# A change to a kernel

A Trainium2 kernel in raw Bass. Each change is traced through the code before it is run; then its result is given, and at the end why.

## The inputs

The reference program's inputs, by name, type and shape:

~~~text
x: float32 [4, 512, 512]
ctx_1024: float32 [4, 512, 256]
L0_xattn_Wq: float32 [128, 256]
L0_xattn_bq: float32 [128]
L0_xattn_Wk: float32 [128, 256]
L0_xattn_bk: float32 [128]
L0_ffn_ln1_w: float32 [512]
L0_ffn_ln2_w: float32 [512]
L0_ffn_wq: float32 [512, 2048]
L0_ffn_wk: float32 [512, 2048]
L0_ffn_wv: float32 [512, 2048]
L0_ffn_wo: float32 [2048, 512]
L0_ffn_gate_w: float32 [16, 512]
L0_ffn_eg_w: float32 [16, 352, 512]
L0_ffn_eu_w: float32 [16, 352, 512]
L0_ffn_ed_w: float32 [16, 512, 352]
L0_ffn_sg_w: float32 [704, 512]
L0_ffn_su_w: float32 [704, 512]
L0_ffn_sd_w: float32 [512, 704]
~~~

## The kernel

This version passes the check below. Parts that the changes do not touch are left out, as marked.

~~~python
from contextlib import ExitStack
import concourse.bass as bass
from concourse import mybir
F32 = mybir.dt.float32
F32R = mybir.dt.float32r
BF16 = mybir.dt.bfloat16
I32 = mybir.dt.int32
U32 = mybir.dt.uint32
ALU = mybir.AluOpType
ACT = mybir.ActivationFunctionType
AX = mybir.AxisListType
P = 128
NB = 4
S = 512
D = 512
DC = D // P
C = 256
CC = C // P
ST = S // P
T = NB * S
TT = T // P
H = 16
HD = 128
HP = H // 2
E = 16
TOPK = 6
I = 352
NSH = 2
NE = E + NSH
IT = [(0, 128), (128, 128), (256, 96)]
BT = 256
NBLOCKS = (T * TOPK + E * (BT - 1)) // BT // 2 * 2 + 2
SLOTS = NBLOCKS * BT
# ... lines 34 to 37 left out
ONE = 1
def matmul3(nc, out, lhs, rhs, start, stop):
    nc.tensor.matmul(out, lhs[0], rhs[0], start=start, stop=False)
    nc.tensor.matmul(out, lhs[0], rhs[1], start=False, stop=False)
    return nc.tensor.matmul(out, lhs[1], rhs[0], start=False, stop=stop)
# ... lines 43 to 48 left out
def constants(nc, sem, ident, ident16, causal, neg_half, eps):
    made = sem("const_made")
    with nc.Block() as block:
        @block.gpsimd
        def _(pool):
# ... lines 54 to 56 left out
            nc.gpsimd.memset(eps[:, 0, :], LN_EPS).then_inc(made, 1)
            nc.gpsimd.memset(eps[:, 1, :], RMS_EPS).then_inc(made, 1)
            pool.wait_ge(made, 5)
            nc.gpsimd.affine_select(out=ident[:], in_=ident[:], compare_op=ALU.not_equal, fill=1.0, base=0,
                                    pattern=[[-1, P]], channel_multiplier=1).then_inc(made, 1)
            nc.gpsimd.affine_select(out=causal[:], in_=causal[:], compare_op=ALU.is_ge, fill=MASKED, base=0,
# ... lines 63 to 76 stand in the diff
        xT = [sb(f"xT_{s}", [P, ST, S], F32R) for s in ("hi", "lo")]
        aT = [w[:, 0:ST * S].rearrange("p (j m) -> p j m", j=ST) for w in space]
        prob = sb("prob1", [P, ST, S])
        norm = sb("norm1", [P, ST, S])
# ... lines 81 to 88 left out
        rinv = sb("rinv1", [P, ST])
        ps_qk, ps_e = ps[0:2], ps[2:4] + ps[0:2]
# ... lines 91 to 97 stand in the diff
        pe_t, act_t, dve_t = sem("pe_t1"), sem("act_t1"), sem("dve_t1")
        pe_e, dve_max, act_exp = sem("pe_e1"), sem("dve_max1"), sem("act_exp1")
        dve_ri, act_nrm = sem("dve_ri1"), sem("act_nrm")
        pe_m, dve_x1 = sem("pe_m"), sem("dve_x1")
        pool_s1, act_hs, dve_h = sem("pool_s1"), sem("act_hs"), sem("dve_h1")
        x_tile = lambda n: 3 * ST * n - ST if n else 0
        h_tile = lambda n: 3 * ST * (n + 1) - (ST if n == NB - 1 else 0)
        a_tile = lambda n: 3 * ST * n + ST
        block = ctx.enter_context(nc.Block())
# ... lines 107 to 120 stand in the diff
                if n + 2 < NB:
                    sp.wait_ge(spilled[u], 16)
                    sp.wait_ge(act_hs, ST * (n + 1))
                    sp.dma_start(X[u][:], x[n + 2]).then_inc(ld_x[u], 16)
# ... lines 125 to 127 left out
        def _(pool):
            done = [0]
            def step(out, a, b, op):
                done[0] += 1
                nc.gpsimd.tensor_tensor(out, a, b, op).then_inc(pool_c, 1)
                pool.wait_ge(pool_c, done[0])
            def deviation(k, ready):
# ... lines 135 to 138 left out
                nc.gpsimd.tensor_tensor(shift[:, k, :], shift[:, k, :], rstd[:, k, :], ALU.mult).then_inc(ready, 1)
            def of_x(n):
                pool.wait_ge(dve_mv, ST * (n + 1))
                deviation(0, pool_x)
# ... lines 143 to 149 stand in the diff
                    low_feat(n + 1)
# ... lines 151 to 158 left out
        def _(pe):
            def transposed(src, i, k):
                if k >= ST:
                    pe.wait_ge(dve_t, k - ST + 1)
                for j in range(ST):
                    last = nc.tensor.transpose(ps_t[i][:, j * P:(j + 1) * P], src[:, i, j * P:(j + 1) * P], ident[:])
                last.then_inc(pe_t, 1)
            def normed_rows(n):
                for i in range(ST):
                    pe.wait_ge(dve_h, ST * n + i + 1)
# ... lines 169 to 176 stand in the diff
                        last = matmul3(nc, ps_qk[m][:], [w[:, m, c, :] for w in w_s], [f[:, c, :] for f in feat_s],
                                       c == 0, c == CC - 1)
                    last.then_inc(pe_qk, 1)
# ... lines 180 to 202 left out
        def _(act):
# ... lines 204 to 218 left out
            def normed_x1(n):
                act.wait_ge(pool_s1, n + 1)
                for i in range(ST):
                    nc.scalar.activation(HS[:, (ST * n + i) * D:(ST * n + i + 1) * D], X[n % 2][:, i, :], ACT.Identity,
                                         bias=shift[:, 1, i:i + 1], scale=rstd[:, 1, i:i + 1]).then_inc(act_hs, 1)
# ... lines 224 to 230 stand in the diff
            high_feat(0)
# ... lines 232 to 258 left out
        def _(dve):
# ... lines 260 to 270 left out
            def normed(n, i):
                row = slice((ST * n + i) * D, (ST * n + i + 1) * D)
                dve.wait_ge(act_hs, ST * n + i + 1)
                nc.vector.scalar_tensor_tensor(out=norm[:, i, :], in0=HS[:, row], scalar=rms[:, i:i + 1],
                                               in1=ln1b[:], op0=ALU.mult, op1=ALU.mult).then_inc(dve_h, 1)
            def low_of_rows(n):
                for i in range(ST):
                    w = slice((ST * n + i) * P, (ST * n + i + 1) * P)
                    low_of_tile(hT[1][:, :, w], hT[0][:, :, w], i, h_tile(n) + i)
            dve.wait_ge(ld_w, 16)
# ... lines 281 to 286 stand in the diff
                    dve.wait_ge(act_qk, 2 * n + m + 1)
                    nc.vector.scalar_tensor_tensor(out=qkT[1][:, m, :], in0=ps_qk[m][:], scalar=bias[:, m:m + 1],
                                                   in1=qkT[0][:, m, :].bitcast(F32), op0=ALU.add,
                                                   op1=ALU.subtract).then_inc(dve_qk, 1)
# ... lines 291 to 309 left out
                for i in range(ST):
# ... lines 311 to 313 left out
                    nc.vector.bn_stats(st6[:, 1, i, :], X[n % 2][:, i, :]).then_inc(dve_st1, 1)
# ... lines 315 to 317 left out
            dve.wait_ge(pool_x1, NB)
# ... lines 319 to 331 stand in the diff
        v_s = [sb(f"v_{s}", [P, TT, 2 * HD], F32R) for s in ("hi", "lo")]
        qkT = [sb(f"qkT_{s}", [P, 2, S], F32R) for s in ("hi", "lo")]
        prob = [sb(f"prob_{i}", [P, (i + 1) * P]) for i in range(ST)]
        pT = [w[:, 0:ST * S].rearrange("p (j t) -> p j t", j=ST) for w in space]
# ... lines 336 to 339 left out
        zero = sb("zero", [P, 1])
        ps_t, ps_p, ps_w = ps[2:4], ps[4:6], ps[6:8] + ps[2:4]
        ps_s = [ps_p[1], ps_p[0], ps[1], ps[0]]
        TILES = list(reversed(range(ST)))
        ps_o = ps_t[0]
# ... lines 345 to 351 stand in the diff
        pe_s, dve_max, act_exp = count("pe_s"), count("dve_max"), count("act_exp")
# ... lines 353 to 359 stand in the diff
        block = ctx.enter_context(nc.Block())
        @block.sync
# ... lines 362 to 393 stand in the diff
                    if job == 0:
                        pool.wait_ge(pe_qk, ONE + 2 * STEPS * g)
                    elif job == 1:
# ... lines 397 to 403 left out
        def _(pe):
            def project(hh, b, m, c):
                last = matmul3(nc, ps_p[m][:], [w[:, m, c, :] for w in wqk_s[hh]],
                               [h[:, c, b * S:(b + 1) * S] for h in hT], c == 0, c == DC - 1)
                if c == DC - 1:
                    last.then_inc(pe_qk, 1)
            def output(s, i, n):
# ... lines 411 to 423 stand in the diff
                    else:
                        pe.wait_ge(dve_v, ONE + VG * g + v - 1)
                    for k in range(2):
                        for c in range(DC):
                            last = matmul3(nc, ps_p[v % 2][:, k * 2 * HD:(k + 1) * 2 * HD],
# ... lines 429 to 431 left out
                for s in range(STEPS):
# ... lines 433 to 436 left out
                    for i in TILES:
# ... lines 438 to 440 left out
                                [k[:, 1, 0:width[i]] for k in qkT], True, False)
# ... lines 442 to 455 stand in the diff
                    for k, i in enumerate(TILES):
# ... lines 457 to 460 left out
                        for j in range(i + 1):
                            last = nc.tensor.transpose(ps_t[k % 2][:, j * P:(j + 1) * P], prob[i][:, j * P:(j + 1) * P], ident[:])
# ... lines 463 to 466 left out
                    for j in range(ST):
# ... lines 468 to 475 left out
                        last = nc.tensor.matmul(o, v_hi, p_lo, start=False, stop=j == ST - 1)
                    last.then_inc(pe_o, 1)
# ... lines 478 to 481 left out
        def _(act):
# ... lines 483 to 489 stand in the diff
                for v in range(VG):
                    act.wait_ge(pe_v, ONE + VG * g + v + 1)
                    nc.scalar.copy(v_s[0][:, 2 * v:2 * v + 2, :],
# ... lines 493 to 498 stand in the diff
                                             bias=negmax[:, s % 2, i:i + 1],
                                             accum_out=rsum[:, s % 2, i:i + 1]).then_inc(act_exp, 1)
                    high_qk(0, 2 * n + 3)
                    for k, i in enumerate(TILES):
# ... lines 503 to 509 left out
        def _(dve):
# ... lines 511 to 515 left out
            def add_output(s, n):
                dve.wait_ge(dve_ri, ONE + n)
                dve.wait_ge(dve_acc, ONE + ST * n)
                for i in range(ST):
                    tile = (s - 1) % NB * ST + i
                    dve.wait_ge(pe_w, ONE + ST * n + i + 1)
# ... lines 522 to 528 stand in the diff
                for v in range(VG):
                    dve.wait_ge(act_v, ONE + VG * g + v + 1)
                    nc.vector.tensor_tensor(v_s[1][:, 2 * v:2 * v + 2, :], ps_p[v % 2][:].rearrange("p (k n) -> p k n", k=2),
# ... lines 532 to 537 stand in the diff
                                                ALU.max, negate=True).then_inc(dve_max, 1)
# ... lines 539 to 552 left out
def normed_again(nc, sem, ps, ident, neg_half, eps, HS, hT, logits, rows, pad_rows, ln2, gateT, spill, space, wgu0):
    NG = TT // ST
    GU = 2 * DC * I
    PIECE = GU // NG
    with ExitStack() as ctx:
        sb = lambda name, shape, dt=F32: ctx.enter_context(nc.sbuf_tensor(name, shape, dt))
# ... lines 559 to 561 left out
        gate_s = [sb(f"gate_{s}", [P, DC, P], F32R) for s in ("hi", "lo")]
# ... lines 563 to 569 left out
        w_raw = sb("w_raw3", [P, GU])
        w_s = space
# ... lines 572 to 574 left out
        pool_z, act_g, dve_g, act_w, pool_w = sem("pool_z"), sem("act_g"), sem("dve_g"), sem("act_w3"), sem("pool_w3")
        dve_st, dve_mv, pool_c, pool_r = sem("dve_st3"), sem("dve_mv3"), sem("pool_c3"), sem("pool_r3")
        dve_h, pe_t, act_t, dve_t = sem("dve_h3"), sem("pe_t3"), sem("act_t3"), sem("dve_t3")
# ... lines 578 to 602 left out
            def step(out, a, b, op):
                done[0] += 1
                nc.gpsimd.tensor_tensor(out, a, b, op).then_inc(pool_c, 1)
                pool.wait_ge(pool_c, done[0])
# ... lines 607 to 710 left out
def shared_expert(nc, sem, ps, ident, HS, hT, logits, token_of, weight_of, expert_of, first_wgu,
# ... lines 712 to 714 left out
    JOBS, POOL_JOBS = 6, 3
    NI = len(IT)
    wgu = all_wgu[E:NE]
    with ExitStack() as ctx:
        sb = lambda name, shape, dt=F32: ctx.enter_context(nc.sbuf_tensor(name, shape, dt))
        raw = sb("wx_raw", [P, NI * D])
        wgu_s = [first_wgu, [sb(f"wgu_1{s}", [P, 2, DC, I], F32R) for s in ("hi", "lo")]]
        wdn_s = [sb(f"wdn_{s}", [P, NI, D], F32R) for s in ("hi", "lo")]
        hh = [[sb(f"hh_{k}{s}", [P, NI, S], F32R) for s in ("hi", "lo")] for k in range(2)]
        silu = sb("silu", [P, S])
        prod = sb("prod", [P, S])
# ... lines 726 to 731 left out
        before = sb("before", [P, P], BF16)
# ... lines 733 to 747 left out
        ps_g, ps_u, ps_d, ps_r, ps_c = ps[0:2], ps[2:4], ps[4:6], ps[6], ps[7]
        ld_w, pool_hi, pool_lo, pool_0 = sem("ld_w4"), sem("pool_hi4"), sem("pool_lo4"), sem("pool_04")
        pe_g, pe_u, act_s, dve_p, act_h, dve_h = (sem(k) for k in ("pe_g", "pe_u", "act_s", "dve_p", "act_h4", "dve_h4"))
        pe_d, dve_acc, stored = sem("pe_d"), sem("dve_acc4"), sem("stored")
        dve_r, dve_c, act_e, pe_r = sem("dve_r"), sem("dve_c"), sem("act_e"), sem("pe_r")
        pool_f, ld_f, scattered, ld_t, pe_tt, dve_tt = (sem(k) for k in ("pool_f", "ld_f4", "scattered", "ld_t", "pe_tt", "dve_tt"))
# ... lines 754 to 759 left out
            def load(src):
                sp.dma_start(raw[:, 0:src.shape[-1]], src).then_inc(ld_w, 16)
# ... lines 762 to 820 left out
            def down(n):
                if n == 0:
                    pe.wait_ge(pool_lo, 1)
                elif n == NBLK:
                    pe.wait_ge(dve_late, 1)
                pe.wait_ge(dve_h, NI * (n + 1))
                for i in range(ST):
                    if ST * n + i >= 2:
                        pe.wait_ge(dve_acc, ST * n + i - 1)
                    for c, (_, w) in enumerate(IT):
                        last = matmul3(nc, ps_d[i % 2][:], [h[0:w, c, i * P:(i + 1) * P] for h in hh[n % 2]],
                                       [x[0:w, c, :] for x in wdn_s], c == 0, c == NI - 1)
                    last.then_inc(pe_d, 1)
# ... lines 834 to 883 left out
            def step(ins):
                done[0] += 1
                ins.then_inc(dve_c, 1)
                dve.wait_ge(dve_c, done[0])
# ... lines 888 to 988 left out
def add_down(nc, dve, n, HS, ps_d, pe_d, dve_acc, NBLK):
    if n:
        dve.wait_ge(dve_acc, ST * n)
    for i in range(ST):
# ... lines 993 to 995 left out
        nc.vector.tensor_tensor(hs, ps_d[i % 2][:], hs, ALU.add).then_inc(dve_acc, 1)
def routed_experts(nc, sem, ps, ident, token_of, weight_of, expert_of, rows, first_wgu, wgu, wdn, out):
    NI = len(IT)
    HALVES = BT // P
# ... lines 1000 to 1005 stand in the diff
        counters, count = counting(sem)
        gu_raw = [sb(f"gu_raw{q}", [P, GU]) for q in range(2)]
        dn_raw = [sb(f"dn_raw{q}", [P, DN]) for q in range(2)]
        gu_s = [first_wgu, [sb(f"gu_1{s}", [P, 2, DC, I], F32R) for s in ("hi", "lo")]]
        dn_s = [[sb(f"dn_{q}{s}", [P, NI, D], F32R) for s in ("hi", "lo")] for q in range(2)]
        xg = [sb(f"xg{q}", [P, HALVES, D]) for q in range(2)]
        xT = [[sb(f"xT5_{q}{s}", [P, DC, BT], F32R) for s in ("hi", "lo")] for q in range(2)]
        hh = [[sb(f"hh5_{q}{s}", [P, NI, BT], F32R) for s in ("hi", "lo")] for q in range(2)]
        silu = [sb(f"silu5_{k}", [P, BT]) for k in range(2)]
        prod = [sb(f"prod5_{k}", [P, BT]) for k in range(2)]
        y = [sb(f"y{q}", [P, HALVES, D]) for q in range(2)]
        gidx = [[sb(f"gidx{q}{h}", [P, 1], U32) for h in range(HALVES)] for q in range(2)]
        sidx = [[sb(f"sidx{q}{h}", [P, 1], U32) for h in range(HALVES)] for q in range(2)]
        carry = sb("carry5", [P, 1])
        STARTS = 3
        begin = sb("begin", [P, STARTS])
        FIRST = 16 * STARTS
        SPLIT = ONE + PIECES
# ... lines 1024 to 1030 stand in the diff
        block = ctx.enter_context(nc.Block())
        def gu_piece(buf, k):
            return buf.rearrange("p m c i -> p (m c i)")[:, k * GU // GUP:(k + 1) * GU // GUP]
        @block.sync
        def _(sp):
            def expert(n):
# ... lines 1037 to 1050 stand in the diff
                for h in range(HALVES):
                    nc.gpsimd.indirect_dma_start(xg[q][:, h, :], None, rows, bass.IndirectOffsetOnAxis(ap=gidx[q][h][:], axis=0),
                                                 bounds_check=T + BT - 1, oob_is_err=True).then_inc(ld_x[q], 16)
            def scatter(q):
                for h in range(HALVES):
                    nc.gpsimd.indirect_dma_start(out, bass.IndirectOffsetOnAxis(ap=sidx[q][h][:], axis=0), y[q][:, h, :], None,
                                                 bounds_check=T + BT - 1, oob_is_err=True,
                                                 compute_op=ALU.add).then_inc(added, 16)
            def take_waits(done):
                pool.wait_ge(pool_c, ONE + done)
                nc.gpsimd.tensor_tensor(carry[:], ident[:, 0:1], ident[:, 0:1], ALU.add).then_inc(pool_c, 1)
# ... lines 1062 to 1077 stand in the diff
                    pool.wait_ge(pe_x, ONE + HALVES * (n + 1))
                    take_waits(2 * n)
                    gather(q)
                    pool.wait_ge(dve_y, ONE + HALVES * n)
# ... lines 1082 to 1094 stand in the diff
                for h in range(HALVES):
# ... lines 1096 to 1126 stand in the diff
                act.wait_ge(pe_x, ONE + HALVES * (n + 1) + h + 1)
                nc.scalar.copy(xT[q][0][:, :, h * P:(h + 1) * P], ps_t[h][:].rearrange("p (j t) -> p j t", j=DC)).then_inc(act_x, 1)
            def high_gu(q, k):
# ... lines 1130 to 1169 stand in the diff
                dve.wait_ge(act_x, ONE + HALVES * (n + 1) + h + 1)
                w = slice(h * P, (h + 1) * P)
                nc.vector.tensor_tensor(xT[q][1][:, :, w], ps_t[h][:].rearrange("p (j t) -> p j t", j=DC),
                                        xT[q][0][:, :, w].bitcast(F32), ALU.subtract).then_inc(dve_x, 1)
            def low_gu(q, k, done):
                dve.wait_ge(act_w, ONE + done)
                nc.vector.tensor_tensor(gu_piece(gu_s[q][1][:], k), gu_raw[q][:, k * GU // GUP:(k + 1) * GU // GUP],
                                        gu_piece(gu_s[q][0][:], k).bitcast(F32), ALU.subtract).then_inc(dve_w, 1)
            def low_dn(q, c, done):
                dve.wait_ge(act_w, ONE + done)
                nc.vector.tensor_tensor(dn_s[q][1][:, c, :], dn_raw[q][:, c * D:(c + 1) * D],
                                        dn_s[q][0][:, c, :].bitcast(F32), ALU.subtract).then_inc(dve_w, 1)
            for q in range(2):
                for h in range(HALVES):
# ... lines 1184 to 1237 stand in the diff
        sem = lambda name: ctx.enter_context(nc.semaphore(name))
        spill = nc.dram_tensor("x1_spill", [NB, P, ST, D], F32, kind="Internal").ap()
        rows = nc.dram_tensor("normed_rows", [T + BT, D], F32, kind="Internal").ap()
# ... lines 1241 to 1243 left out
        ident = sb("ident", [P, P])
        ident16 = sb("ident16", [P, P], BF16)
        causal = sb("causal", [P, P], BF16)
        neg_half = sb("neg_half", [P, ST])
        eps = sb("eps", [P, 2, ST])
        ps = [ctx.enter_context(nc.psum_tensor(f"ps{k}", [P, 512], F32)) for k in range(8)]
        constants(nc, sem, ident, ident16, causal, neg_half, eps)
        token_of = sb("token_of", [P, SLOTS // P + 8], U32)
        weight_of = sb("weight_of", [P, SLOTS // P + 2])
        expert_of = sb("expert_of", [1, NEXP], I32)
        space = [sb(f"space_{s}", [P, 2 * DC * I], F32R) for s in ("hi", "lo")]
        first_wgu = [w[:].rearrange("p (m c i) -> p m c i", m=2, c=DC) for w in space]
# ... lines 1256 to 1263 stand in the diff
            shared_expert(nc, sem, ps, ident, HS, hT, logits, token_of, weight_of, expert_of, first_wgu, wgu, wdn[E:NE],
                          table, tiled(out), pads(out))
        routed_experts(nc, sem, ps, ident, token_of, weight_of, expert_of, rows, first_wgu, wgu, wdn, out)
# ... lines 1267 to 1274 left out
    down = np.concatenate([w("ed_w").transpose(0, 2, 1), w("sd_w").T.reshape(NSH, I, D)])
    down = np.concatenate([down, np.zeros((NE, len(IT) * P - I, D), np.float32)], axis=1)
# ... lines 1277 to 1300 left out
~~~

## The check

Each version is built for the chip and then run in the instruction-level simulator with its race detector on. The run must end, and the outputs must be finite and agree with the reference within bounds. A version can fail by a data race, a semaphore race, a deadlock, NaN or inf, wrong values, a read of memory that it has not written, or a refusal by the build. The simulator fills memory that was never written with NaN and refuses most reads of bytes that still belong to an earlier tile.

## Change 1, to the kernel above

~~~diff
--- before.py
+++ after.py
@@ -63,14 +63,15 @@
                                     pattern=[[-1, P]], channel_multiplier=1).then_inc(made, 1)
             pool.wait_ge(made, 7)
             nc.gpsimd.tensor_copy(ident16[:], ident[:]).then_inc(made, 1)
-def cross_attention(nc, sem, ps, ident, neg_half, eps, HS, hT, space, x, ctxT, wqkT, bqk, ln1, spill):
+def cross_attention(nc, sem, ps, ident, neg_half, eps, HS, hT, space, x, ctxT, wqkT, bqk, ln1, spill,
+                    next_raw, next_w, ld_next):
     with ExitStack() as ctx:
         sb = lambda name, shape, dt=F32: ctx.enter_context(nc.sbuf_tensor(name, shape, dt))
         X = [sb(f"x_{u}", [P, ST, S]) for u in range(2)]
         feat = [sb(f"feat_{u}", [P, CC, S]) for u in range(2)]
         feat_s = [sb(f"feat_{s}", [P, CC, S], F32R) for s in ("hi", "lo")]
         w_raw = sb("wqk_raw", [P, 2, CC, P])
-        w_s = [sb(f"wqk1_{s}", [P, 2, CC, P], F32R) for s in ("hi", "lo")]
+        w_s = [w[:, ST * S:ST * S + 2 * CC * P].rearrange("p (m c n) -> p m c n", m=2, c=CC) for w in space]
         bias = sb("bqk", [P, 2])
         ln1b = sb("ln1b", [P, D])
         qkT = [sb(f"qkT1_{s}", [P, 2, S], F32R) for s in ("hi", "lo")]
@@ -91,7 +92,8 @@
         ps_t = ps_m = ps[4:8]
         ld_w, ld_b, ld_x, ld_f = sem("ld_w"), sem("ld_b"), [sem(f"ld_x{u}") for u in range(2)], [sem(f"ld_f{u}") for u in range(2)]
         spilled = [sem(f"spilled{u}") for u in range(2)]
-        act_w, dve_w, act_f, pool_f = sem("act_w1"), sem("dve_w1"), sem("act_f"), sem("pool_f1")
+        act_w, dve_w = sem("act_w1"), sem("dve_w1")
+        act_f, dve_f, pool_f = sem("act_f"), sem("dve_f1"), sem("pool_f1")
         pe_qk, act_qk, dve_qk = sem("pe_qk1"), sem("act_qk1"), sem("dve_qk1")
         dve_st, dve_mv, pool_x, act_xn = sem("dve_st"), sem("dve_mv"), sem("pool_x"), sem("act_xn")
         dve_st1, dve_mv1, pool_x1, pool_c = sem("dve_st1"), sem("dve_mv1"), sem("pool_x1"), sem("pool_c1")
@@ -107,14 +109,19 @@
         @block.sync
         def _(sp):
             sp.dma_start(w_raw[:], wqkT).then_inc(ld_w, 16)
-            sp.dma_start(feat[0][:], ctxT[0]).then_inc(ld_f[0], 16)
+            sp.dma_start(X[0][:], x[0]).then_inc(ld_x[0], 16)
             sp.dma_start(ln1b[:], ln1.partition_broadcast(P)).then_inc(ld_b, 16)
             sp.dma_start(feat[1][:], ctxT[1]).then_inc(ld_f[1], 16)
             sp.dma_start(X[1][:], x[1]).then_inc(ld_x[1], 16)
+            for raw, src, landed in zip(next_raw, next_w, ld_next):
+                sp.dma_start(raw[:], src).then_inc(landed, 16)
             for n in range(NB):
                 u = n % 2
                 if n + 2 < NB:
-                    sp.wait_ge(pool_f, n + 1)
+                    if n:
+                        sp.wait_ge(pool_f, n)
+                    else:
+                        sp.wait_ge(dve_f, 1)
                     sp.dma_start(feat[u][:], ctxT[n + 2]).then_inc(ld_f[u], 16)
                 sp.wait_ge(dve_x1, ST * (n + 1))
                 sp.dma_start(spill[n], X[u][:]).then_inc(spilled[u], 16)
@@ -143,7 +150,6 @@
             def low_feat(n):
                 pool.wait_ge(act_f, n + 1)
                 nc.gpsimd.tensor_tensor(feat_s[1][:], feat[n % 2][:], feat_s[0][:].bitcast(F32), ALU.subtract).then_inc(pool_f, 1)
-            low_feat(0)
             of_x(0)
             for n in range(NB):
                 if n + 1 < NB:
@@ -169,8 +175,10 @@
                     transposed(norm, i, h_tile(n) + i)
             pe.wait_ge(dve_w, 1)
             for n in range(NB):
-                pe.wait_ge(pool_f, n + 1)
-                if n:
+                if n == 0:
+                    pe.wait_ge(dve_f, 1)
+                else:
+                    pe.wait_ge(pool_f, n)
                     pe.wait_ge(act_exp, ST * n)
                 for m in range(2):
                     for c in range(CC):
@@ -224,7 +232,7 @@
             def normed_rows(n):
                 for i in range(ST):
                     high_of_tile(hT[0][:, :, (ST * n + i) * P:(ST * n + i + 1) * P], i, h_tile(n) + i)
-            act.dma_start(X[0][:], x[0]).then_inc(ld_x[0], 16)
+            act.dma_start(feat[0][:], ctxT[0]).then_inc(ld_f[0], 16)
             act.dma_start(bias[:], bqk).then_inc(ld_b, 16)
             act.wait_ge(ld_w, 16)
             nc.scalar.copy(w_s[0][:], w_raw[:]).then_inc(act_w, 1)
@@ -281,6 +289,8 @@
             dve.wait_ge(act_w, 1)
             nc.vector.tensor_tensor(w_s[1][:], w_raw[:], w_s[0][:].bitcast(F32), ALU.subtract).then_inc(dve_w, 1)
             statistics(0)
+            dve.wait_ge(act_f, 1)
+            nc.vector.tensor_tensor(feat_s[1][:], feat[0][:], feat_s[0][:].bitcast(F32), ALU.subtract).then_inc(dve_f, 1)
             dve.wait_ge(ld_b, 32)
             for n in range(NB):
                 for m in range(2):
@@ -319,13 +329,12 @@
             for i in range(ST):
                 normed(NB - 1, i)
             low_of_rows(NB - 1)
-def self_attention(nc, sem, ps, ident, ident16, causal, HS, hT, space, wqk, wv, wo):
+def self_attention(nc, sem, ps, ident, ident16, causal, HS, hT, space, raw, ld_raw, wqk, wv, wo):
     STEPS = 2 * NB
     VG = TT // 2
     with ExitStack() as ctx:
         sb = lambda name, shape, dt=F32: ctx.enter_context(nc.sbuf_tensor(name, shape, dt))
         counters, count = counting(sem)
-        raw = [sb(f"w_raw{r}", [P, 1024]) for r in range(2)]
         wqk_s = [[sb(f"wqk_{hh}{s}", [P, 2, DC, HD], F32R) for s in ("hi", "lo")] for hh in range(2)]
         wv_s = [sb(f"wv_{s}", [P, DC, 2 * HD], F32R) for s in ("hi", "lo")]
         wo_s = [sb(f"wo_{s}", [P, 2, D], F32R) for s in ("hi", "lo")]
@@ -345,7 +354,7 @@
         SCALE = float(HD) ** -0.5
         width = [max(2, i + 1) * P for i in range(ST)]
         first = [0, P, 2 * P, 2 * P]
-        ld_raw = [sem(f"ld_raw{r}") for r in range(2)]
+        act_first, dve_first = sem("act_first"), sem("dve_first")
         pool_hi, pool_lo, pool_0 = count("pool_hi"), count("pool_lo"), sem("pool_0")
         pe_qk, act_qk, dve_qk = count("pe_qk"), count("act_qk"), count("dve_qk")
         pe_v, act_v, dve_v = count("pe_v"), count("act_v"), count("dve_v")
@@ -353,7 +362,7 @@
         pe_t, act_t, dve_t = count("pe_t"), count("act_t"), count("dve_t")
         pe_o, act_o, dve_o = count("pe_o"), count("act_o"), count("dve_o")
         dve_ri, pe_w, dve_acc = count("dve_ri"), count("pe_w"), count("dve_acc")
-        JOBS, EARLY = 4, 2
+        JOBS, EARLY = 4, 1
         flat_qk = [[w[:].rearrange("p a c n -> p (a c n)") for w in wqk_s[hh]] for hh in range(2)]
         flat_v = [w[:].rearrange("p c n -> p (c n)") for w in wv_s]
         flat_o = [w[:].rearrange("p a n -> p (a n)") for w in wo_s]
@@ -362,32 +371,29 @@
         def _(sp):
             def load(r, src):
                 sp.dma_start(raw[r][:], src.rearrange("a p n -> p (a n)")).then_inc(ld_raw[r], 16)
-            load(0, wqk[0:1])
-            load(1, wv[0:1])
+            sp.wait_ge(dve_first, 1)
             with sp.Fori(0, HP) as g:
                 for job in range(JOBS):
                     src = [wqk[bass.ds(2 * g + 1, 1)], wo[bass.ds(g, 1)], wqk[bass.ds(2 * g + 2, 1)], wv[bass.ds(g + 1, 1)]][job]
-                    sp.wait_ge(pool_lo, ONE + JOBS * g + job + 1)
+                    sp.wait_ge(pool_lo, ONE + JOBS * g + job)
                     load(job % 2, src)
         @block.gpsimd
         def _(pool):
             for counter in counters:
                 nc.gpsimd.sem_inc(counter, ONE)
+            def split(r, dst, done):
+                nc.gpsimd.tensor_tensor(dst[0], raw[r][:], zero[:].to_broadcast([P, 1024]), ALU.add).then_inc(pool_hi, 1)
+                pool.wait_ge(pool_hi, ONE + done + 1)
+                nc.gpsimd.tensor_tensor(dst[1], raw[r][:], dst[0].bitcast(F32), ALU.subtract).then_inc(pool_lo, 1)
+            nc.gpsimd.memset(zero[:], 0.0).then_inc(pool_0, 1)
+            pool.wait_ge(pool_0, 1)
+            pool.wait_ge(ld_raw[1], 16)
+            split(1, flat_v, 0)
             for buf in oT + wo_s:
                 nc.gpsimd.memset(buf[:].bitcast(F32), 0.0).then_inc(pool_0, 1)
             for buf in pT:
                 nc.gpsimd.memset(buf[:].bitcast(F32), 0.0).then_inc(pool_0, 1)
             nc.gpsimd.memset(rinv[:], 0.0).then_inc(pool_0, 1)
-            nc.gpsimd.memset(zero[:], 0.0).then_inc(pool_0, 1)
-            pool.wait_ge(pool_0, 8)
-            def split(r, dst, done):
-                nc.gpsimd.tensor_tensor(dst[0], raw[r][:], zero[:].to_broadcast([P, 1024]), ALU.add).then_inc(pool_hi, 1)
-                pool.wait_ge(pool_hi, ONE + done + 1)
-                nc.gpsimd.tensor_tensor(dst[1], raw[r][:], dst[0].bitcast(F32), ALU.subtract).then_inc(pool_lo, 1)
-            pool.wait_ge(ld_raw[0], 16)
-            split(0, flat_qk[0], 0)
-            pool.wait_ge(ld_raw[1], 16)
-            split(1, flat_v, 1)
             with pool.Fori(0, HP) as g:
                 for job in range(JOBS):
                     pool.wait_ge(ld_raw[job % 2], 32 * g + 16 * (job // 2) + 32)
@@ -411,13 +417,13 @@
                 hh = (s - 1) % STEPS // NB
                 matmul3(nc, ps_w[i][:], [o[:, i * P:(i + 1) * P] for o in oT], [w[:, hh, :] for w in wo_s],
                         True, True).then_inc(pe_w, 1)
-            pe.wait_ge(pool_0, 8)
-            pe.wait_ge(pool_lo, ONE + 1)
+            pe.wait_ge(pool_0, 1)
+            pe.wait_ge(dve_first, 1)
             for m in range(2):
                 for c in range(DC):
                     project(0, 0, m, c)
             with pe.Fori(0, HP) as g:
-                pe.wait_ge(pool_lo, ONE + JOBS * g + 2)
+                pe.wait_ge(pool_lo, ONE + JOBS * g + EARLY)
                 for v in range(VG):
                     if v < 2:
                         pe.wait_ge(dve_qk, ONE + 2 * STEPS * g + v + 1)
@@ -442,14 +448,16 @@
                         nc.tensor.matmul(ps_s[i][:, i * P:(i + 1) * P], ident16[:], causal[:],
                                          start=False, stop=True).then_inc(pe_s, 1)
                     pe.wait_ge(dve_o, ONE + n)
-                    if s == 1:
-                        pe.wait_ge(pool_lo, ONE + JOBS * g + 4)
+                    if s == 0:
+                        pe.wait_ge(pool_0, 8)
+                    elif s == 1:
+                        pe.wait_ge(pool_lo, ONE + JOBS * g + EARLY + 2)
                     for i in range(ST):
                         output(s, i, n)
                     if s + 1 == NB:
-                        pe.wait_ge(pool_lo, ONE + JOBS * g + 3)
+                        pe.wait_ge(pool_lo, ONE + JOBS * g + EARLY + 1)
                     elif s + 1 == STEPS:
-                        pe.wait_ge(pool_lo, ONE + JOBS * g + 5)
+                        pe.wait_ge(pool_lo, ONE + JOBS * g + EARLY + 3)
                     pe.wait_ge(act_exp, ONE + ST * n + ST)
                     for c in range(DC):
                         project(*nxt, 0, c)
@@ -483,7 +491,9 @@
             def high_qk(m, done):
                 act.wait_ge(pe_qk, ONE + done)
                 nc.scalar.mul(qkT[0][:, m, :], ps_p[m][:], SCALE if m == 0 else 1.0).then_inc(act_qk, 1)
-            act.wait_ge(pool_0, 8)
+            act.wait_ge(pool_0, 1)
+            act.wait_ge(ld_raw[0], 16)
+            nc.scalar.copy(flat_qk[0][0], raw[0][:]).then_inc(act_first, 1)
             high_qk(0, 1)
             high_qk(1, 2)
             with act.Fori(0, HP) as g:
@@ -493,6 +503,8 @@
                                    ps_p[v % 2][:].rearrange("p (k n) -> p k n", k=2)).then_inc(act_v, 1)
                 for s in range(STEPS):
                     n = STEPS * g + s
+                    if s == 0:
+                        act.wait_ge(pool_0, 8)
                     for k, i in enumerate(TILES):
                         act.wait_ge(dve_max, ONE + ST * n + k + 1)
                         nc.scalar.activation(prob[i][:], ps_s[i][:, 0:(i + 1) * P], ACT.Exp,
@@ -522,7 +534,10 @@
                     hs = HS[:, tile * D:(tile + 1) * D]
                     nc.vector.scalar_tensor_tensor(out=hs, in0=ps_w[i][:], scalar=rinv[:, (s - 1) % 2, i:i + 1],
                                                    in1=hs, op0=ALU.mult, op1=ALU.add).then_inc(dve_acc, 1)
-            dve.wait_ge(pool_0, 8)
+            dve.wait_ge(pool_0, 1)
+            dve.wait_ge(ld_raw[0], 16)
+            dve.wait_ge(act_first, 1)
+            nc.vector.tensor_tensor(flat_qk[0][1], raw[0][:], flat_qk[0][0].bitcast(F32), ALU.subtract).then_inc(dve_first, 1)
             low_qk(0, 1)
             low_qk(1, 2)
             with dve.Fori(0, HP) as g:
@@ -532,6 +547,8 @@
                                             v_s[0][:, 2 * v:2 * v + 2, :].bitcast(F32), ALU.subtract).then_inc(dve_v, 1)
                 for s in range(STEPS):
                     n = STEPS * g + s
+                    if s == 0:
+                        dve.wait_ge(pool_0, 8)
                     for k, i in enumerate(TILES):
                         dve.wait_ge(pe_s, ONE + ST * n + k + 1)
                         nc.vector.tensor_reduce(negmax[:, s % 2, i:i + 1], ps_s[i][:, 0:(i + 1) * P], AX.X,
@@ -1000,6 +1017,7 @@
     GU, DN = 2 * DC * I, NI * D
     GUP, DNP = 4, NI
     PIECES = GUP + DNP
+    TURNS = NBLOCKS // 2 - 1
     assert HALVES == 2 and NBLOCKS % 2 == 0
     with ExitStack() as ctx:
         sb = lambda name, shape, dt=F32: ctx.enter_context(nc.sbuf_tensor(name, shape, dt))
@@ -1024,7 +1042,7 @@
         ps_g, ps_u, ps_t, ps_d = ps[0:2], ps[2:4], ps[4:6], ps[6:8]
         ld_gu, ld_dn, ld_x = ([sem(f"{k}{q}") for q in range(2)] for k in ("ld_gu", "ld_dn", "ld_xg"))
         added, pool_c = sem("added"), count("pool_c5")
-        pool_0 = sem("pool_05")
+        pool_0, dve_0 = sem("pool_05"), sem("dve_05")
         act_w, dve_w, act_x, dve_x, pe_x = (count(k) for k in ("act_w5", "dve_w5", "act_x", "dve_x", "pe_x"))
         pe_g, pe_u, act_s, dve_p, act_h, dve_h = (count(k) for k in ("pe_g5", "pe_u5", "act_s5", "dve_p5", "act_h5", "dve_h5"))
         pe_d, dve_y, dve_i = count("pe_d5"), count("dve_y"), count("dve_i")
@@ -1037,14 +1055,17 @@
                 return sp.value_load(expert_of[0:1, n], min_val=0, max_val=E - 1)
             def load(buf, src, e, landed):
                 sp.dma_start(buf[:], src[bass.ds(e, 1)].rearrange("a p n -> p (a n)")).then_inc(landed, 16)
-            with sp.Fori(0, NBLOCKS // 2) as g:
+            def step(g, q, more=True):
+                n = 2 * g + q
+                this = expert(bass.ds(n, 1))
+                sp.wait_ge(dve_w, SPLIT + PIECES * (n - 1))
+                load(dn_raw[q], wdn, this, ld_dn[q])
+                if more:
+                    load(gu_raw[1 - q], wgu, expert(bass.ds(n + 1, 1)), ld_gu[1 - q])
+            with sp.Fori(0, TURNS) as g:
                 for q in range(2):
-                    n = 2 * g + q
-                    this, following = expert(bass.ds(n, 1)), expert(bass.ds(n + 1, 1))
-                    sp.wait_ge(dve_w, SPLIT + PIECES * (n - 1))
-                    load(dn_raw[q], wdn, this, ld_dn[q])
-                    load(gu_raw[1 - q], wgu, following, ld_gu[1 - q])
-            sp.wait_ge(ld_gu[0], 16 * (NBLOCKS // 2))
+                    step(g, q)
+            step(TURNS, 0, False)
         @block.gpsimd
         def _(pool):
             def gather(q):
@@ -1062,16 +1083,16 @@
             for counter in counters:
                 nc.gpsimd.sem_inc(counter, ONE)
             nc.gpsimd.sem_inc(dve_w, PIECES)
-            for buf in [y[0], carry] + [b for b in dn_s[1] + hh[1]]:
-                nc.gpsimd.memset(buf[:].bitcast(F32), 0.0).then_inc(pool_0, 1)
-            pool.wait_ge(pool_0, 6)
             pool.wait_ge(dve_i, ONE + 1)
+            gather(0)
+            gather(1)
             for k in range(STARTS):
                 nc.gpsimd.dma_start(begin[:, k:k + 1], ident[:, 0:1]).then_inc(added, 16)
+            for buf in [y[0], carry]:
+                nc.gpsimd.memset(buf[:], 0.0).then_inc(pool_0, 1)
+            pool.wait_ge(pool_0, 2)
             pool.wait_ge(added, FIRST)
-            gather(0)
-            gather(1)
-            with pool.Fori(0, NBLOCKS // 2) as g:
+            with pool.Fori(0, TURNS) as g:
                 for q in range(2):
                     n = 2 * g + q
                     pool.wait_ge(dve_i, ONE + n + 2)
@@ -1082,13 +1103,13 @@
                     pool.wait_ge(added, FIRST + 16 * HALVES * n)
                     take_waits(2 * n + 1)
                     scatter(q)
-            pool.wait_ge(dve_i, ONE + NBLOCKS + 2)
-            pool.wait_ge(dve_y, ONE + HALVES * NBLOCKS)
-            pool.wait_ge(added, FIRST + 16 * HALVES * NBLOCKS)
-            scatter(0)
-            pool.wait_ge(added, FIRST + 16 * HALVES * (NBLOCKS + 1))
-            for q in range(2):
-                pool.wait_ge(ld_x[q], 16 * HALVES * (NBLOCKS // 2 + 1))
+            for n in range(2 * TURNS, 2 * TURNS + 3):
+                pool.wait_ge(dve_i, ONE + n + 2)
+                pool.wait_ge(dve_y, ONE + HALVES * n)
+                pool.wait_ge(added, FIRST + 16 * HALVES * n)
+                scatter(n % 2)
+            pool.wait_ge(added, FIRST + 16 * HALVES * (2 * TURNS + 3))
+            pool.wait_ge(ld_x[1], 16 * HALVES * (TURNS + 1))
         @block.tensor
         def _(pe):
             def transposed(q):
@@ -1096,31 +1117,39 @@
                     for j in range(DC):
                         last = nc.tensor.transpose(ps_t[h][:, j * P:(j + 1) * P], xg[q][:, h, j * P:(j + 1) * P], ident[:])
                     last.then_inc(pe_x, 1)
-            pe.wait_ge(pool_0, 6)
             pe.wait_ge(ld_x[0], 16 * HALVES)
             transposed(0)
-            with pe.Fori(0, NBLOCKS // 2) as g:
-                for q in range(2):
-                    n = 2 * g + q
-                    pe.wait_ge(dve_x, ONE + HALVES * (n + 1))
-                    pe.wait_ge(dve_w, SPLIT + PIECES * n)
-                    for c, (i0, w) in enumerate(IT):
-                        k = (NI * q + c) % 2
-                        pe.wait_ge(dve_p, ONE + NI * n + max(c - 1, 0))
-                        for m, bank in enumerate((ps_g[k], ps_u[k])):
-                            for j in range(DC):
-                                last = matmul3(nc, bank[0:w, 0:BT], [x[:, m, j, i0:i0 + w] for x in gu_s[q]],
-                                               [x[:, j, :] for x in xT[q]], j == 0, j == DC - 1)
-                            last.then_inc((pe_g, pe_u)[m], 1)
+            pe.wait_ge(dve_0, 4)
+            def down(n, q):
+                pe.wait_ge(dve_h, ONE + NI * n)
+                pe.wait_ge(dve_y, ONE + HALVES * n)
+                for h in range(HALVES):
+                    for c, (_, w) in enumerate(IT):
+                        last = matmul3(nc, ps_d[h][:], [x[0:w, c, h * P:(h + 1) * P] for x in hh[1 - q]],
+                                       [x[0:w, c, :] for x in dn_s[1 - q]], c == 0, c == NI - 1)
+                    last.then_inc(pe_d, 1)
+            def step(g, q, more=True):
+                n = 2 * g + q
+                pe.wait_ge(dve_x, ONE + HALVES * (n + 1))
+                pe.wait_ge(dve_w, SPLIT + PIECES * n)
+                for c, (i0, w) in enumerate(IT):
+                    k = (NI * q + c) % 2
+                    pe.wait_ge(dve_p, ONE + NI * n + max(c - 1, 0))
+                    for m, bank in enumerate((ps_g[k], ps_u[k])):
+                        for j in range(DC):
+                            last = matmul3(nc, bank[0:w, 0:BT], [x[:, m, j, i0:i0 + w] for x in gu_s[q]],
+                                           [x[:, j, :] for x in xT[q]], j == 0, j == DC - 1)
+                        last.then_inc((pe_g, pe_u)[m], 1)
+                if more:
                     pe.wait_ge(ld_x[1 - q], 16 * HALVES * (g + 1 + q))
                     transposed(1 - q)
-                    pe.wait_ge(dve_h, ONE + NI * n)
-                    pe.wait_ge(dve_y, ONE + HALVES * n)
-                    for h in range(HALVES):
-                        for c, (_, w) in enumerate(IT):
-                            last = matmul3(nc, ps_d[h][:], [x[0:w, c, h * P:(h + 1) * P] for x in hh[1 - q]],
-                                           [x[0:w, c, :] for x in dn_s[1 - q]], c == 0, c == NI - 1)
-                        last.then_inc(pe_d, 1)
+                down(n, q)
+            with pe.Fori(0, TURNS) as g:
+                for q in range(2):
+                    step(g, q)
+            step(TURNS, 0, False)
+            pe.wait_ge(dve_w, SPLIT + PIECES * 2 * TURNS + DNP)
+            down(2 * TURNS + 1, 1)
         @block.scalar
         def _(act):
             def high_rows(q, n, h):
@@ -1130,40 +1159,49 @@
                 nc.scalar.copy(gu_piece(gu_s[q][0][:], k), gu_raw[q][:, k * GU // GUP:(k + 1) * GU // GUP]).then_inc(act_w, 1)
             def high_dn(q, c):
                 nc.scalar.copy(dn_s[q][0][:, c, :], dn_raw[q][:, c * D:(c + 1) * D]).then_inc(act_w, 1)
-            act.wait_ge(pool_0, 6)
             for h in range(HALVES):
                 high_rows(0, -1, h)
-            with act.Fori(0, NBLOCKS // 2) as g:
-                for q in range(2):
-                    n = 2 * g + q
-                    def gated(c):
-                        k, w = (NI * q + c) % 2, IT[c][1]
-                        act.wait_ge(pe_g, ONE + NI * n + c + 1)
-                        act.wait_ge(dve_p, ONE + NI * n + max(c - 1, 0))
-                        nc.scalar.activation(silu[k][0:w, :], ps_g[k][0:w, 0:BT], ACT.Silu).then_inc(act_s, 1)
-                    def high_product(c):
-                        k, w = (NI * q + c) % 2, IT[c][1]
-                        act.wait_ge(dve_p, ONE + NI * n + c + 1)
-                        nc.scalar.copy(hh[q][0][0:w, c, :], prod[k][0:w, :]).then_inc(act_h, 1)
-                    act.wait_ge(ld_dn[q], 16 * (g + 1))
-                    act.wait_ge(pe_d, ONE + HALVES * n)
-                    high_dn(q, 0)
-                    high_dn(q, 1)
+            act.wait_ge(dve_0, 4)
+            def step(g, q, more=True):
+                n = 2 * g + q
+                def gated(c):
+                    k, w = (NI * q + c) % 2, IT[c][1]
+                    act.wait_ge(pe_g, ONE + NI * n + c + 1)
+                    act.wait_ge(dve_p, ONE + NI * n + max(c - 1, 0))
+                    nc.scalar.activation(silu[k][0:w, :], ps_g[k][0:w, 0:BT], ACT.Silu).then_inc(act_s, 1)
+                def high_product(c):
+                    k, w = (NI * q + c) % 2, IT[c][1]
+                    act.wait_ge(dve_p, ONE + NI * n + c + 1)
+                    nc.scalar.copy(hh[q][0][0:w, c, :], prod[k][0:w, :]).then_inc(act_h, 1)
+                def ahead(k):
+                    if more:
+                        high_gu(1 - q, k)
+                act.wait_ge(ld_dn[q], 16 * (g + 1))
+                act.wait_ge(pe_d, ONE + HALVES * n)
+                high_dn(q, 0)
+                high_dn(q, 1)
+                if more:
                     act.wait_ge(ld_gu[1 - q], 16 * (g + 1))
                     act.wait_ge(pe_u, ONE + NI * n)
-                    high_gu(1 - q, 0)
-                    gated(0)
-                    high_dn(q, 2)
-                    high_product(0)
-                    high_gu(1 - q, 1)
-                    gated(1)
-                    high_gu(1 - q, 2)
-                    high_product(1)
-                    gated(2)
+                ahead(0)
+                gated(0)
+                high_dn(q, 2)
+                high_product(0)
+                ahead(1)
+                gated(1)
+                ahead(2)
+                high_product(1)
+                gated(2)
+                if more:
                     high_rows(1 - q, n, 0)
-                    high_product(2)
+                high_product(2)
+                if more:
                     high_rows(1 - q, n, 1)
-                    high_gu(1 - q, 3)
+                ahead(3)
+            with act.Fori(0, TURNS) as g:
+                for q in range(2):
+                    step(g, q)
+            step(TURNS, 0, False)
         @block.vector
         def _(dve):
             def low_rows(q, n, h):
@@ -1184,54 +1222,71 @@
                     at = HALVES * (q + 2) + h
                     last = nc.vector.tensor_copy(gidx[q][h][:], token_of[:, at:at + 1])
             last.then_inc(dve_i, 1)
-            dve.wait_ge(pool_0, 6)
+            for buf in dn_s[1] + hh[1]:
+                nc.vector.memset(buf[:].bitcast(F32), 0.0).then_inc(dve_0, 1)
+            dve.wait_ge(pool_0, 2)
             for h in range(HALVES):
                 low_rows(0, -1, h)
-            with dve.Fori(0, NBLOCKS // 2) as g:
-                for q in range(2):
-                    n = 2 * g + q
-                    split = PIECES * n
-                    def product(c):
-                        k, w = (NI * q + c) % 2, IT[c][1]
-                        dve.wait_ge(act_s, ONE + NI * n + c + 1)
-                        dve.wait_ge(pe_u, ONE + NI * n + c + 1)
-                        dve.wait_ge(dve_h, ONE + NI * n + max(c - 1, 0))
-                        nc.vector.tensor_tensor(prod[k][0:w, :], ps_u[k][0:w, 0:BT], silu[k][0:w, :], ALU.mult).then_inc(dve_p, 1)
-                    def low_product(c):
-                        k, w = (NI * q + c) % 2, IT[c][1]
-                        dve.wait_ge(act_h, ONE + NI * n + c + 1)
-                        nc.vector.tensor_tensor(hh[q][1][0:w, c, :], prod[k][0:w, :], hh[q][0][0:w, c, :].bitcast(F32),
-                                                ALU.subtract).then_inc(dve_h, 1)
-                    dve.wait_ge(added, FIRST + 16 * HALVES * (n - 1))
-                    for h in range(HALVES):
-                        nc.vector.tensor_copy(sidx[q][h][:], token_of[:, bass.ds(HALVES * n + h, 1)])
+            def add_indices(n, q):
+                dve.wait_ge(added, FIRST + 16 * HALVES * (n - 1))
+                for h in range(HALVES):
+                    last = nc.vector.tensor_copy(sidx[q][h][:], token_of[:, bass.ds(HALVES * n + h, 1)])
+                return last
+            def weigh(n, q):
+                dve.wait_ge(added, FIRST + 16 * HALVES * n)
+                for h in range(HALVES):
+                    dve.wait_ge(pe_d, ONE + HALVES * n + h + 1)
+                    nc.vector.tensor_scalar(y[1 - q][:, h, :], ps_d[h][:], weight_of[:, bass.ds(HALVES * n + h, 1)], None,
+                                            ALU.mult).then_inc(dve_y, 1)
+            def step(g, q, more=True):
+                n = 2 * g + q
+                split = PIECES * n
+                def product(c):
+                    k, w = (NI * q + c) % 2, IT[c][1]
+                    dve.wait_ge(act_s, ONE + NI * n + c + 1)
+                    dve.wait_ge(pe_u, ONE + NI * n + c + 1)
+                    dve.wait_ge(dve_h, ONE + NI * n + max(c - 1, 0))
+                    nc.vector.tensor_tensor(prod[k][0:w, :], ps_u[k][0:w, 0:BT], silu[k][0:w, :], ALU.mult).then_inc(dve_p, 1)
+                def low_product(c):
+                    k, w = (NI * q + c) % 2, IT[c][1]
+                    dve.wait_ge(act_h, ONE + NI * n + c + 1)
+                    nc.vector.tensor_tensor(hh[q][1][0:w, c, :], prod[k][0:w, :], hh[q][0][0:w, c, :].bitcast(F32),
+                                            ALU.subtract).then_inc(dve_h, 1)
+                def ahead(k, done):
+                    if more:
+                        low_gu(1 - q, k, split + done)
+                last = add_indices(n, q)
+                if more:
                     for h in range(HALVES):
                         last = nc.vector.tensor_copy(gidx[q][h][:], token_of[:, bass.ds(HALVES * (n + 4) + h, 1)])
-                    last.then_inc(dve_i, 1)
-                    low_dn(q, 0, split + 1)
-                    low_dn(q, 1, split + 2)
-                    low_gu(1 - q, 0, split + 3)
-                    product(0)
-                    low_dn(q, 2, split + 4)
-                    low_product(0)
-                    low_gu(1 - q, 1, split + 5)
-                    product(1)
-                    low_gu(1 - q, 2, split + 6)
-                    low_product(1)
-                    product(2)
+                last.then_inc(dve_i, 1)
+                low_dn(q, 0, split + 1)
+                low_dn(q, 1, split + 2)
+                ahead(0, 3)
+                product(0)
+                low_dn(q, 2, split + (4 if more else 3))
+                low_product(0)
+                ahead(1, 5)
+                product(1)
+                ahead(2, 6)
+                low_product(1)
+                product(2)
+                if more:
                     low_rows(1 - q, n, 0)
-                    low_product(2)
+                low_product(2)
+                if more:
                     low_rows(1 - q, n, 1)
-                    low_gu(1 - q, 3, split + 7)
-                    dve.wait_ge(added, FIRST + 16 * HALVES * n)
-                    for h in range(HALVES):
-                        dve.wait_ge(pe_d, ONE + HALVES * n + h + 1)
-                        nc.vector.tensor_scalar(y[1 - q][:, h, :], ps_d[h][:], weight_of[:, bass.ds(HALVES * n + h, 1)], None,
-                                                ALU.mult).then_inc(dve_y, 1)
-            dve.wait_ge(added, FIRST + 16 * HALVES * NBLOCKS)
-            for h in range(HALVES):
-                last = nc.vector.tensor_copy(sidx[0][h][:], token_of[:, HALVES * NBLOCKS + h:HALVES * NBLOCKS + h + 1])
-            last.then_inc(dve_i, 1)
+                ahead(3, 7)
+                weigh(n, q)
+            dve.wait_ge(added, FIRST)
+            with dve.Fori(0, TURNS) as g:
+                for q in range(2):
+                    step(g, q)
+            step(TURNS, 0, False)
+            n = 2 * TURNS + 1
+            add_indices(n, 1).then_inc(dve_i, 1)
+            weigh(n, 1)
+            add_indices(n + 1, 0).then_inc(dve_i, 1)
 def program(nc, x, ctxT, wqkT, bqk, ln1, ln2, wqk, wv, wo, gateT, wgu, wdn, out):
     with ExitStack() as ctx:
         sb = lambda name, shape, dt=F32: ctx.enter_context(nc.sbuf_tensor(name, shape, dt))
@@ -1256,8 +1311,12 @@
         with ExitStack() as stream:
             HS = stream.enter_context(nc.sbuf_tensor("HS", [P, TT * D], F32))
             hT = [stream.enter_context(nc.sbuf_tensor(f"hT_{s}", [P, DC, T], F32R)) for s in ("hi", "lo")]
-            cross_attention(nc, sem, ps, ident, neg_half, eps, HS, hT, space, x, ctxT, wqkT, bqk, ln1, spill)
-            self_attention(nc, sem, ps, ident, ident16, causal, HS, hT, space, wqk, wv, wo)
+            with ExitStack() as weights:
+                raw = [weights.enter_context(nc.sbuf_tensor(f"w_raw{r}", [P, 1024], F32)) for r in range(2)]
+                ld_raw = [sem(f"ld_raw{r}") for r in range(2)]
+                cross_attention(nc, sem, ps, ident, neg_half, eps, HS, hT, space, x, ctxT, wqkT, bqk, ln1, spill,
+                                raw, (wqk[0], wv[0]), ld_raw)
+                self_attention(nc, sem, ps, ident, ident16, causal, HS, hT, space, raw, ld_raw, wqk, wv, wo)
             logits = stream.enter_context(nc.sbuf_tensor("logits", [P, TT, E], F32))
             normed_again(nc, sem, ps, ident, neg_half, eps, HS, hT, logits, tiled(rows), pads(rows), ln2, gateT, spill,
                          space, wgu[E])
~~~

### Trace

1. Hunks in order.
- `cross_attention`: new parameters. `w_s` becomes a view of `space`. `dve_f` is added. `feat[0]` and `X[0]` swap DMA queues. Two loads go into `next_raw`. `low_feat(0)` moves from gpsimd to vector, with new waits on sp and PE.
- `self_attention`: `raw` and `ld_raw` come from outside. The first qk split moves to act and dve (`act_first`, `dve_first`). `EARLY` goes from 2 to 1. The memsets other than that of `zero` follow the v split, and `pool_0` waits split into 1 and 8.
- `routed_experts`: `TURNS` is 31 and the last blocks are peeled. Gathers come first. Four memsets move to vector (`dve_0`).
- `program`: allocates `raw` and `ld_raw` around both phases.

2. Does the `w_s` view fit and stay private? `space` has 2·4·352 = 2816 columns. The view takes 2048 to 2048+512 = 2560, while `aT` and later `pT` take 0:2048. Its shape is 2·2·128 = 512. The bytes are disjoint, and act (hi) and dve (lo) write them before `pe.wait_ge(dve_w, 1)`.

3. Space in `cross_attention`, in bytes per partition.
- Outer: small constants 1072, `token_of` 544, `weight_of` 520, `expert_of` about 264, `space` 22528, `HS` 32768, `hT` 65536, in total 123232.
- Phase: X 16384, feat 8192, feat_s 8192, w_raw 2048, bias 8, ln1b 2048, qkT 8192, xT 16384, prob 8192, norm 8192, rinv 16, in total 77848. `raw` adds 8192.
- The sum is 209272 against about 208 KiB (224 KiB less the 16 KiB DMA scratch given by the Trainium skill's SBUF page). That leaves about 3,500 bytes for the unprinted lines 81 to 88. The printed uses there (`st6`, `shift`, `rstd`, `rms`) are columns of a few elements, so the sum points to a fit, though not the full list.

4. Feature split. DVE waits `act_f` 1, then writes `feat_s[1]` and raises `dve_f`. PE at n=0 waits `dve_f` 1; at n=1 it waits `pool_f` 1, given by `low_feat(1)`; at n=3 it waits `pool_f` 3, from the third call. Can sp overwrite `feat[0]` early? At n=0 sp waits `dve_f` 1, which follows act's read through `act_f`. At n=1 it waits `pool_f` 1, the only low read of `feat[1]` before that load. `low_feat(1)` overwrites `feat_s[1]` after `act_f` 2. What `high_feat(1)` waits for is in left-out lines; old and new PE both gate their matmuls on the low split, so a PE wait there still covers the read. `ld_b` still totals 32, and X[0] still raises `ld_x[0]`. No cycle appears: DVE's `statistics(0)` needs only X[0].

5. Prefetch. `wqk[0]` and `wv[0]` are [P, 1024], matching `raw`. Each raises its `ld_raw` to 16. Readers are act and dve after `ld_raw[0]` 16 and pool after `ld_raw[1]` 16, so the phase end need not order the DMA. The buffers sit in the `weights` stack and outlive both phases.

6. Self-attention counts. `pool_lo` above ONE is 1 after the v split, then 1+4g+job+1 after each job. sp at g=0 waits `dve_first`, then ONE for `raw[0]`. Job 1 waits ONE+1 (v split done). Job 2 waits ONE+2 (job 0 done), and job 3 ONE+3. At g=7, job 0 waits ONE+28, the count after g=6's job 2, the last reader of `raw[0]`. `ld_raw` waits remain 32g+16(job//2)+32, right with one early load each. Later loads on a shared semaphore follow consumption of the earlier one.

7. PE waits: v needs ONE+4g+1. wo needs two jobs more (EARLY+2), hh=1 one more, and the next qk three more; all agree. The loop's split call (397 to 403) is not printed; whether its base uses `EARLY` cannot be seen, and `EARLY` has no printed old use, which suggests that it does.

8. Are zeroed buffers touched before `pool_0` 8? The increments are zero 1, oT and wo_s 4, pT 2, rinv 1, making 8. Pool reads only `zero`, after value 1. PE waits 8 before `output` at s=0, act before the first exp, and dve before the first reduction. The first projections and v use none of them. Later memsets are issued after pool passes value 1, so the value-1 waits name the first memset. All engines' first increments of counted semaphores follow `pool_0` 1, after the `sem_inc` calls. `pool_hi` is ONE+1 after the first high split, as waited for.

9. Could pool's wo split collide with its own earlier memset of `wo_s`? Not if the job 1 wait is for PE's `output` at s=0, which stands behind `pe.wait_ge(pool_0, 8)`. The job 1 wait is left out.

10. Routed counts. NBLOCKS = 16368//256 = 63, then 62+2 = 64, so TURNS = 31. Real blocks are 0 to 62. The loop runs n = 0..61 and the peeled step is n=62. `down(63, 1)` reads `hh[0]`, `dn_s[0]`, which is block 62. Is its data ready? `dve_h` reaches 63·3 = 189, as waited for. `dve_w` reaches SPLIT+434+3, exactly the wait. In the peeled step act's third `act_w` is `high_dn(q, 2)`, and dve waits split+3.

11. Loads: `ld_gu[0]` gets 31 loads, and at g=30, q=1 the wait is 16·31. `ld_dn[0]` gets 32, with wait 16·32. The last gather into `xg[1]` (n=61) is unused but waited for at 32·32. PE's last transpose waits `ld_x[0]` 32·32, given by 1+31 gathers.

12. Tail scatters. `dve_i` above ONE is 64, 65, 66 after n=62, 63, 64, which are pool's waits n+2. `dve_y` reaches 124, 126, 128. `weigh(63)` needs `added` FIRST+32·63, that is scatter 62, whose `dve_i` and `dve_y` already exist. `add_indices(64, 0)` needs the same. PE's `down(63)` needs `dve_y` 126, from `weigh(62)`, which needs `down(62)`. There is no cycle. Token column 129 is below 136, weight column 127 below 130. The final `added` is FIRST+32·65, from scatters 0..64.

13. Start-up. Does moving gathers first expose `gidx`? They follow `dve_i` ONE+1. DVE rewrites `gidx[0]` only after `low_rows(0,-1)`, which follows `act_x`, `pe_x` and `ld_x[0]` 32; `gidx[1]` rests likewise on step 0's rows. PE raises `pe_x` only after a gather, hence after the `sem_inc` calls. The zeros of `dn_s[1]` and `hh[1]` are covered by `dve_0` 4 on PE and act. y[0] and carry are covered by `pool_0` 2. Vector may memset SBUF viewed as F32.

14. Weighing. No printed line leads to a fault. The riskiest new access is `down(2 * TURNS + 1, 1)` reading `dn_s[0]`, closed by `pe.wait_ge(dve_w, SPLIT + PIECES * 2 * TURNS + DNP)`. What remains is the unprinted allocations against about 3,500 bytes and the unseen split base. A pass is the forecast.

Verdict before the run: it passes the check (chance of passing: 85 in 100).

### Result

The version passed the check.

## Why change 1 passed

A near version failed with a semaphore race:

~~~text
SemaphoreRace: DVE (I-7075) waits for semaphore $220 added >= 16, which can be met by Pool (I-6000) (incremented it to 16) and also by Pool (I-6002) (incremented it to 48): on hardware the wait may pass after either.
~~~

From that version to this one:

~~~diff
--- before.py
+++ after.py
@@ -1279,4 +1279,5 @@
                 ahead(3, 7)
                 weigh(n, q)
+            dve.wait_ge(added, FIRST)
             with dve.Fori(0, TURNS) as g:
                 for q in range(2):
~~~

The easiest place to break is DVE's first wait on `added`. In `add_indices` at n=0, `FIRST + 16 * HALVES * (n - 1)` is 48 - 32 = 16, while three `begin` DMAs each add 16 with no wait between them.

The near version lacks `dve.wait_ge(added, FIRST)`, the only differing line. Its message reports exactly a wait for 16 that increments reaching 16 or 48 can meet. I-6000 and I-6002 are likely the first and third `begin` DMAs. The rule behind the message is that, for DMAs sharing a semaphore and a wait that is not already met, an increment that the wait did not count must be ordered after the wait or after the increments that the wait counted; the third `begin` DMA is ordered after neither. The Trainium skill's DMA page adds that two in-flight DMAs sharing a semaphore can mix their partial counts.

The added line needs all three DMAs (48). Pool's first scatter stands behind its own `pool.wait_ge(added, FIRST)`, so nothing else can supply that count. The n=0 wait for 16 and the n=1 wait for 48 are then already met; n=2 waits for 80, the first scatter pair.

The old kernel needed no such line. Its gathers followed pool's wait for `FIRST`, so `low_rows(0, -1)`, through `act_x`, `pe_x` and `ld_x[0]`, implied 48. Now `gather(0)` precedes that wait, and `dve.wait_ge(pool_0, 2)` does not imply it either.

The trace in hindsight. The forecast was right. No step decided the real risk: step 13 followed the moved gathers through `gidx`, `pe_x` and the zeroed buffers, but did not ask what DVE still knows about `added`, and step 1 does not list `dve.wait_ge(added, FIRST)`. Step 14 names `down(2 * TURNS + 1, 1)` as riskiest; its counts, 189 for `dve_h` and 434+3 above SPLIT for `dve_w`, recount correctly, yet the near run points elsewhere.

Step 3 rested on unprinted allocations against about 3,500 bytes; the pass shows that they fit. Step 7 left the loop's split base open; the pass makes a wrong base unlikely. Step 4's wait in `high_feat` and step 9's job 1 wait are also left out; the simulator reported nothing there, and a chip is not run.

To carry over. When start-up gathers move ahead of a wait on a shared DMA semaphore, recompute every other engine's first wait on it, and check that each engine still has an ordered path past the full start-up count.
